# Four-layer message-passing graph network with attention, convolution and tensor-product edge layers

A Trainium2 kernel in raw Bass, and a series of changes to it. Each change is traced through the code, then its result is given.

The kernel keeps node features `x` and sums `acc` in SBUF and alternates node phases, seven tiles of 128 nodes per round, with edge passes over 220 groups of four chunk items. In an edge pass SP loads indices and edge data into four slots, G gathers source rows from a DRAM table, and V builds one-hot matrices `sel`. PE multiplies `sel` with the messages into banks 0 to 3, and V adds those banks into the tile of `acc` that `tile_of` names. `pipeline` issues the stages with lags: eight steps unrolled with integer numbers, a `Fori` loop with register-held numbers, then a tail. Explicit semaphores order everything: thresholds grow with the group or round number, and each `Phase` clears its semaphores between two all-engine barriers.

## The inputs

The reference program's inputs, by name, type and shape:

~~~text
x: float32 [6250, 128]
src: int32 [106250]
dst: int32 [106250]
edge_attr_3: float32 [106250, 3]
edge_attr_64: float32 [106250, 64]
edge_weight: float32 [106250]
L0_gnn_virt_h: float32 [1, 128]
L0_gnn_virt_edge_index: int32 [2, 1]
L0_gnn_Wq: float32 [128, 128]
L0_gnn_bq: float32 [128]
L0_gnn_Wk: float32 [128, 128]
L0_gnn_bk: float32 [128]
L0_gnn_Wv: float32 [128, 128]
L0_gnn_bv: float32 [128]
L1_gnn_W1n: float32 [128, 128]
L1_gnn_b1n: float32 [128]
L1_gnn_W2n: float32 [128, 128]
L1_gnn_b2n: float32 [128]
L1_gnn_W1e: float32 [64, 128]
L1_gnn_b1e: float32 [128]
L1_gnn_W2e: float32 [128, 128]
L1_gnn_b2e: float32 [128]
L1_gnn_gin_eps: float32 []
L1_gnn_rms_w: float32 [128]
L2_gnn_W_up0: float32 [32, 32]
L2_gnn_W_up1: float32 [32, 32]
L2_gnn_mlp_w0: float32 [8, 64]
L2_gnn_mlp_b0: float32 [64]
L2_gnn_mlp_w1: float32 [64, 64]
L2_gnn_mlp_b1: float32 [64]
L2_gnn_mlp_w2: float32 [64, 128]
L2_gnn_mlp_b2: float32 [128]
L2_gnn_W_out0: float32 [64, 32]
L2_gnn_W_out1: float32 [64, 32]
L3_gnn_W_src: float32 [128, 128]
L3_gnn_b_src: float32 [128]
L3_gnn_W_dst: float32 [128, 128]
L3_gnn_b_dst: float32 [128]
L3_gnn_W_v: float32 [128, 128]
L3_gnn_b_v: float32 [128]
~~~

## The kernel

This version passes the check below. Parts that the changes do not touch are left out, as marked.

~~~python
from contextlib import ExitStack
import concourse.bass as bass
from concourse import mybir
P = 128
N_NODES = 6250
N_EDGES = 106250
D = 128
N_TILES = -(-N_NODES // P)
N_CHUNKS = -(-N_EDGES // P)
GROUP = 4
SLOTS = 4
N_GROUPS = -(-(N_CHUNKS + N_TILES - 1) // (GROUP * SLOTS)) * SLOTS
N_ITEMS = GROUP * N_GROUPS
ITEM_TILES = -(-N_ITEMS // P)
ITEMS_PAD = ITEM_TILES * P
BLOCK = 7
N_BLOCKS = N_TILES // BLOCK
assert N_BLOCKS * BLOCK == N_TILES
FULL_TILES = N_NODES // P
REST = N_NODES - FULL_TILES * P
HEADS0, HDIM0 = 8, 16
ED = 64
MUL, NB, RH = 32, 8, 64
SQ3 = 3.0 ** 0.5
AVG = 16.0
FAR = 1 << 20
LOW = -3.0e38
LN_EPS = 1e-5
RMS_EPS = 1.1920929e-07
F32 = mybir.dt.float32
I32 = mybir.dt.int32
ALU = mybir.AluOpType
ACT = mybir.ActivationFunctionType
AX = mybir.AxisListType
DVE_ENGINE = mybir.EngineType.DVE
PE_ENGINE = mybir.EngineType.PE
SP_ENGINE = mybir.EngineType.SP
ds = bass.ds
CLIPPED = "the setup clips tiles and chunks to their tables"
# ... lines 40 to 43 left out
ACC_W = max(W0, W1, W2, W3)
class Counter:
    def __init__(self, sem, by=1):
        self.sem, self.by, self.at, self.per, self.round = sem, by, 0, 0, 0
    def did(self, instruction):
        instruction.then_inc(self.sem, self.by)
        self.at += self.by
        return self, self.at
def wait(engine, *marks):
    last = {}
    for counter, at in marks:
        last[counter] = max(at, last.get(counter, 0))
    for counter, at in last.items():
        engine.wait_ge(counter.sem, counter.round * counter.per + at)
def rounds(nc, counters, engines, n, body, ready):
    for c in counters:
        c.at = c.per = c.round = 0
# ... lines 61 to 63 left out
    with nc.Fori(1, n) as b:
        for c in counters:
            c.round, c.at = b, 0
        for e in engines:
            for c in counters:
                if c.per:
                    e.wait_ge(c.sem, b * c.per)
            e.wait_ge(ready, 1)
        body(b)
    for c in counters:
        assert c.at == c.per
class Phase(ExitStack):
    def __init__(self, nc, tag):
        super().__init__()
        self.nc, self.tag, self.sems = nc, tag, []
    def sb(self, name, shape, dt=F32):
        return self.enter_context(self.nc.sbuf_tensor(f"{self.tag}_{name}", shape, dt))
    def sem(self, name):
        self.sems.append(self.nc.alloc_semaphore(f"{self.tag}_{name}"))
        return self.sems[-1]
    def end(self):
        self.nc.all_engine_barrier()
        self.nc.clear_and_free_semaphores(self.sems)
        self.nc.all_engine_barrier()
class Group:
    def __init__(self, i, slot):
        self.i, self.slot, self.n = i, slot, i * SLOTS + slot
        self.r2 = slot % 2
        self.old = lambda k: not isinstance(self.n, int) or self.n >= k
def pipeline(nc, stages):
    depth = max(lag for lag, _ in stages)
    assert depth <= SLOTS
    def step(i, v):
        for lag, fn in stages:
            u = v - lag
            g = Group(i + u // SLOTS, u % SLOTS)
            if isinstance(g.n, int) and not 0 <= g.n < N_GROUPS:
                continue
            fn(g)
    for s in range(2 * SLOTS):
        step(s // SLOTS, s % SLOTS)
    with nc.Fori(2, N_GROUPS // SLOTS) as i:
        for v in range(SLOTS):
            step(i, v)
    for s in range(N_GROUPS, N_GROUPS + depth):
        step(s // SLOTS, s % SLOTS)
def build(nc, a):
    PE, V, A, G, SP = nc.tensor, nc.vector, nc.scalar, nc.gpsimd, nc.sync
    ENGINES = (PE, V, A, G, SP)
    root = ExitStack()
    def dram(name, shape, dt=F32):
        return nc.dram_tensor(name, shape, dt).ap()
# ... lines 116 to 120 left out
    rhat_d = dram("rhat_d", [P, ITEMS_PAD, 3])
    reset_d = dram("reset_d", [ITEMS_PAD // GROUP, GROUP * P])
    emb_d = dram("emb_d", [ITEMS_PAD // 2, NB, 2, P])
    kv_t = dram("kv_t", [N_TILES * P, 2 * D])
    x1_t = dram("x1_t", [N_TILES * P, D + 1])
    up_t = dram("up_t", [N_TILES * P, D])
    fs_t = dram("fs_t", [N_TILES * P, D])
    fsv_t = dram("fsv_t", [N_TILES * P, 2 * D])
    def by_tile(table):
        return table.rearrange("(t p) d -> p t d", p=P)
    carrier = {e: e.alloc_register(f"carrier{n}") for n, e in enumerate((G, A))}
    def carry(engine):
        engine.reg_alu(carrier[engine], carrier[engine], 0, ALU.mult)
    def sb(ctx, name, shape, dt=F32):
        return ctx.enter_context(nc.sbuf_tensor(name, shape, dt))
    x = sb(root, "x", [P, N_TILES, D])
    acc = sb(root, "acc", [P, N_TILES, ACC_W])
    ident = sb(root, "ident", [P, P])
    node_iota = sb(root, "node_iota", [P, P])
    ones_row = sb(root, "ones_row", [1, P])
    tile_of = sb(root, "tile_of", [1, ITEMS_PAD], I32)
    bank = [root.enter_context(nc.psum_tensor(f"bank{i}", [P, 512], F32)) for i in range(8)]
    def counters(ctx):
        return lambda name, by=1: Counter(ctx.sem(name), by)
# ... lines 145 to 326 left out
    def node_phase(tag, body, weights=()):
        with Phase(nc, tag) as ctx:
            k = NodePhase(ctx)
            k.load(weights(ctx, k) if weights else [])
            body_fn = body(ctx, k)
            V.memset(k.small[:], 0.0).then_inc(k.ready, 1)
            V.wait_ge(k.ready, 1)
            rounds(nc, k.all, (PE, V, A), N_BLOCKS, body_fn, k.ready)
            for e in ENGINES:
                for c in k.all:
                    e.wait_ge(c.sem, c.per * N_BLOCKS)
            ctx.end()
    class NodePhase:
        def __init__(self, ctx):
            self.ctx, self.sb, self.ready = ctx, ctx.sb, ctx.sem("ready")
            make = counters(ctx)
            self.pe, self.v, self.act = make("pe"), make("v"), make("act")
            self.out = make("out", 16)
            self.w = make("w", 16)
            self.prep = make("prep")
            self.all = [self.pe, self.v, self.act, self.out]
            self.small = ctx.sb("small", [P, 4, BLOCK])
            self.square = ctx.sb("square", [P, BLOCK, D])
        def load(self, pairs):
            for to, of in pairs:
                self.w.did(SP.dma_start(to, of))
            if pairs:
                for e in ENGINES:
                    wait(e, (self.w, self.w.at))
        def prepare(self, engine, instruction):
            wait(engine, self.prep.did(instruction))
        def prepared(self):
            for e in ENGINES:
                wait(e, (self.prep, self.prep.at))
        def transpose(self, of, to, ready, banks):
            wait(PE, *ready)
            done = []
            for n, (lo, hi) in enumerate(((0, 4), (4, BLOCK))):
                for j in range(lo, hi):
                    m = PE.transpose(bank[banks[n]][:, (j - lo) * P:(j - lo + 1) * P], of[:, j, :], ident[:])
                m = self.pe.did(m)
                wait(A, m)
                done.append(self.act.did(A.activation(
                    to[:, lo:hi, :], bank[banks[n]][:, 0:(hi - lo) * P].rearrange("p (t d) -> p t d", d=P),
                    ACT.Copy)))
            return done
        def project(self, pairs, ready, banks):
            wait(PE, *ready)
            out = []
            for n, (lo, hi) in enumerate(((0, 4), (4, BLOCK))):
                for j in range(lo, hi):
                    for k, (xt, w) in enumerate(pairs):
                        m = PE.matmul(bank[banks[n]][:, (j - lo) * P:(j - lo + 1) * P], xt[:, j, :], w,
                                      start=(k == 0), stop=(k == len(pairs) - 1))
                out.append((slice(lo, hi), bank[banks[n]][:, 0:(hi - lo) * P].rearrange("p (t d) -> p t d", d=P),
                            self.pe.did(m)))
            return out
        def moment(self, of, ready, eps, col):
            wait(A, *ready)
            m = self.act.did(A.activation(self.square[:], of, ACT.Square))
            wait(V, m)
# ... lines 388 to 395 left out
            return m
        def layernorm(self, z, to, ready):
            wait(V, *ready)
            m = self.v.did(V.tensor_reduce(self.small[:, 0, :], z, AX.X, ALU.add))
            wait(V, m)
            m = self.v.did(V.tensor_scalar(self.small[:, 0, :], self.small[:, 0, :], 1.0 / D, None, ALU.mult))
            wait(V, m)
            m = self.v.did(V.tensor_tensor(z, z, spread(self.small[:, 0, :]), ALU.subtract))
            m = self.moment(z, [m], LN_EPS, 1)
            wait(V, m)
            return self.v.did(V.tensor_tensor(to, z, spread(self.small[:, 1, :]), ALU.mult))
    def spread(col, width=D):
        return col.unsqueeze(2).to_broadcast([P, col.shape[1], width])
    def tiles_of(row):
        return row.unsqueeze(1).to_broadcast([P, BLOCK, row.shape[1]])
    def vec_row(v):
        return v.rearrange("(a n) -> a n", a=1).to_broadcast([P, v.shape[0]])
    def vec_col(v):
        return v.rearrange("(n a) -> n a", a=1)
    def project0(queries):
        def weights(ctx, k):
            k.wqkv, k.bqkv = k.sb("w3", [P, 3 * D]), k.sb("b3", [P, 3 * D])
            pairs = []
            for n, name in enumerate(("k", "v", "q")):
                pairs.append((k.wqkv[:, n * D:(n + 1) * D], a[f"L0_gnn_W{name}"]))
                pairs.append((k.bqkv[:, n * D:(n + 1) * D], vec_row(a[f"L0_gnn_b{name}"])))
            return pairs
        def make(ctx, k):
            xin, xt, kv = k.sb("xin", [P, BLOCK, D]), k.sb("xt", [P, BLOCK, D]), k.sb("kv", [P, BLOCK, 2 * D])
            def body(b):
                own = ds(b * BLOCK, BLOCK)
                m = k.act.did(A.activation(xin[:], x[:, own, :], ACT.Copy))
                ready = k.transpose(xin, xt, [m], (0, 1))
                done = project3(k, xt, ready, k.wqkv, k.bqkv, kv, queries[:, own, :])
                wait(SP, *done)
                k.out.did(SP.dma_start(by_tile(kv_t)[:, own, :], kv[:]))
            return body
        node_phase("proj0", make, weights)
    def project3(k, xt, ready, w, bias, first, rest):
        wait(PE, *ready)
        done = []
        for j in range(BLOCK):
            b = 2 + j % 6
            if j >= 6:
                wait(PE, done[2 * (j - 6) + 1])
            m = k.pe.did(PE.matmul(bank[b][:, 0:3 * D], xt[:, j, :], w[:], start=True, stop=True))
            wait(V, m)
            done.append(k.v.did(V.tensor_tensor(first[:, j, :], bank[b][:, 0:2 * D], bias[:, 0:2 * D], ALU.add)))
            done.append(k.v.did(V.tensor_tensor(rest[:, j, :], bank[b][:, 2 * D:3 * D], bias[:, 2 * D:3 * D],
                                                ALU.add)))
        return done
    def after0(inv_root_deg):
        def make(ctx, k):
            z, t1 = k.sb("z", [P, BLOCK, D]), k.sb("t1", [P, BLOCK, D + 1])
            zs = k.sb("zs", [P, 2, BLOCK, HEADS0])
            def body(b):
# ... lines 452 to 461 left out
                for j in range(BLOCK):
                    m = k.v.did(V.tensor_tensor(
                        z[:, j, :].rearrange("p (h c) -> p h c", h=HEADS0),
                        acc[:, ds(b * BLOCK + j, 1), 0:D].rearrange("p a (h c) -> p (a h) c", h=HEADS0),
                        spread(zs[:, 1, j, :], HDIM0), ALU.mult))
                wait(V, m, mi)
                m = k.v.did(V.tensor_tensor(z[:], z[:], x[:, own, :], ALU.add))
                m = k.layernorm(z[:], x[:, own, :], [m])
                wait(V, m)
                k.v.did(V.tensor_tensor(t1[:, :, 0:D], x[:, own, :], spread(k.small[:, 2, :]), ALU.mult))
                m = k.v.did(V.tensor_copy(t1[:, :, D:D + 1], k.small[:, 2, :].unsqueeze(2)))
                wait(SP, m)
                k.out.did(SP.dma_start(by_tile(x1_t)[:, own, :], t1[:]))
            return body
        node_phase("after0", make)
    def after1(inv_root_deg):
        def weights(ctx, k):
            k.w2e, k.w1n, k.w2n, k.up = (k.sb(n, [P, D]) for n in ("w2e", "w1n", "w2n", "up"))
# ... lines 480 to 490 left out
        def make(ctx, k):
# ... lines 492 to 495 left out
            def body(b):
# ... lines 497 to 506 left out
                for part, ps, done in k.project([(ht, k.w2e[:])], ready, (2, 3)):
                    wait(V, m, done)
                    ms = k.v.did(V.tensor_tensor(z[:, part, :], z[:, part, :], ps, ALU.add))
                wait(V, ms)
# ... lines 511 to 514 left out
                ready = k.transpose(h, ht, [m], (0, 1))
                wait(PE, *ready)
                hid = []
                for n, (lo, hi) in enumerate(((0, 4), (4, BLOCK))):
# ... lines 519 to 523 left out
                m = None
                for part, ps, done in k.project([(h, k.w2n[:])], hid, (2, 3)):
                    wait(V, done)
                    ms = k.v.did(V.tensor_tensor(z[:, part, :], ps, x1[:, part, :], ALU.add))
                wait(V, ms)
# ... lines 529 to 531 left out
                m = k.v.did(V.tensor_tensor(z[:], z[:], spread(k.small[:, 2, :]), ALU.mult))
                wait(V, m)
                m = k.v.did(V.tensor_tensor(z[:], z[:], tiles_of(k.rms[:]), ALU.mult))
                wait(V, m)
                m = k.v.did(V.tensor_tensor(z[:], z[:], x1[:], ALU.add))
                m = k.layernorm(z[:], h[:], [m])
                wait(A, m)
                carry(A)
                mx = k.act.did(A.activation(x[:, own, :], h[:], ACT.Copy))
                ready = k.transpose(h, ht, [m], (0, 1))
                out = []
                for part, ps, done in k.project([(ht, k.up[:])], ready, (2, 3)):
                    wait(V, done)
                    out.append(k.v.did(V.tensor_copy(t2[:, part, :], ps)))
                wait(SP, *out)
                k.out.did(SP.dma_start(by_tile(up_t)[:, own, :], t2[:]))
            return body
        node_phase("after1", make, weights)
    def after2(at_dst):
        def weights(ctx, k):
            k.raw = k.sb("raw", [P, 2, MUL])
# ... lines 553 to 563 left out
        def make(ctx, k):
# ... lines 565 to 573 left out
            def body(b):
                own = ds(b * BLOCK, BLOCK)
                m = k.act.did(A.activation(h[:], acc[:, own, 0:D], ACT.Copy))
                mb = k.act.did(A.activation(z[:], acc[:, own, D:2 * D], ACT.Copy))
                ready = k.transpose(h, ht, [m], (0, 1)) + k.transpose(z, ht2, [mb], (2, 3))
                for part, ps, done in k.project([(ht, k.wo[:, 0, :]), (ht2, k.wo[:, 1, :])], ready, (4, 5)):
                    wait(V, done)
                    m = k.v.did(V.tensor_tensor(z[:, part, :], ps, x[:, ds(b * BLOCK + part.start,
                                                                         part.stop - part.start), :], ALU.add))
                m = k.layernorm(z[:], h[:], [m])
                wait(A, m)
                carry(A)
                k.act.did(A.activation(x[:, own, :], h[:], ACT.Copy))
                ready = k.transpose(h, xt, [m], (0, 1))
                done = project3(k, xt, ready, k.w3, k.b3, t3, at_dst[:, own, 0:D])
                wait(SP, *done)
                k.out.did(SP.dma_start(by_tile(fsv_t)[:, own, :], t3[:]))
                k.out.did(SP.dma_start(by_tile(fs_t)[:, own, :], t3[:, :, 0:D]))
            return body
        node_phase("after2", make, weights)
    def maxima(at_dst):
        def make(ctx, k):
            s, r = k.sb("s", [P, BLOCK, D]), k.sb("r", [P, BLOCK, D])
            def body(b):
                own = ds(b * BLOCK, BLOCK)
                m = k.v.did(V.tensor_tensor(s[:], acc[:, own, 0:D], at_dst[:, own, 0:D], ALU.add))
                wait(A, m)
                m = k.act.did(A.activation(r[:], s[:], ACT.Relu, scale=0.8))
                wait(V, m)
                k.v.did(V.scalar_tensor_tensor(out=at_dst[:, own, D:2 * D], in0=s[:], scalar=0.2, in1=r[:],
                                               op0=ALU.mult, op1=ALU.add))
            return body
        node_phase("maxima", make)
    def after3():
        def make(ctx, k):
            z, s, y = (k.sb(n, [P, BLOCK, D]) for n in ("z", "s", "y"))
            def body(b):
                own = ds(b * BLOCK, BLOCK)
                m = k.v.did(V.tensor_scalar(s[:], acc[:, own, D:2 * D], 1e-30, None, ALU.max))
                wait(V, m)
                m = k.v.did(V.reciprocal(z[:], s[:]))
                wait(V, m)
                m = k.v.did(V.tensor_tensor(z[:], z[:], acc[:, own, 0:D], ALU.mult))
                wait(V, m)
                m = k.v.did(V.tensor_tensor(z[:], z[:], x[:, own, :], ALU.add))
                m = k.layernorm(z[:], y[:], [m])
                wait(A, m)
                carry(A)
                k.act.did(A.activation(x[:, own, :], y[:], ACT.Copy))
            return body
        node_phase("after3", make)
        with nc.semaphore("written") as written:
            SP.dma_start(a["out"][0:FULL_TILES * P, :].rearrange("(t p) d -> p t d", p=P),
                         x[:, 0:FULL_TILES, :]).then_inc(written, 16)
            SP.dma_start(a["out"][FULL_TILES * P:N_NODES, :], x[0:REST, FULL_TILES, :]).then_inc(written, 16)
            SP.wait_ge(written, 32)
    class EdgePass:
        def __init__(self, ctx, table, width, sums, local, fixed=()):
            self.ctx, self.sb, self.sem, self.table, self.sums = ctx, ctx.sb, ctx.sem, table, sums
            self.src = self.sb("src", [P, N_ITEMS], I32)
            self.local = self.sb("local", [P, N_ITEMS])
            self.index = self.sb("index", [P, SLOTS, GROUP], I32)
            self.rows = self.sb("rows", [P, SLOTS, GROUP, width])
            self.sel = self.sb("sel", [P, SLOTS, GROUP, P])
            self.s_index = [self.sem(f"index{u}") for u in range(SLOTS)]
            self.s_rows = [self.sem(f"rows{u}") for u in range(SLOTS)]
            self.s_sel = self.sem("sel")
            self.s_sums = self.sem("sums")
            self.s_added = self.sem("added")
            self.s_load = self.sem("load")
            self.loads = 0
            self.zeroed = self.sem("zeroed")
            self.load([(self.src[:], src_d[:, 0:N_ITEMS]), (self.local[:], local[:, 0:N_ITEMS])] + list(fixed))
            G.memset(acc[:, :, 0:sums], 0.0).then_inc(self.zeroed, 1)
            V.wait_ge(self.zeroed, 1)
        def load(self, pairs):
            for to, of in pairs:
                SP.dma_start(to, of).then_inc(self.s_load, 16)
                self.loads += 16
            for e in ENGINES:
                e.wait_ge(self.s_load, self.loads)
        def gather(self, g, s_free, per=1):
            u = g.slot
            if g.old(SLOTS):
                SP.wait_ge(self.s_rows[u], g.i * 64)
            SP.dma_start(self.index[:, u, :], self.src[:, ds(g.n * GROUP, GROUP)]).then_inc(self.s_index[u], 16)
            G.wait_ge(self.s_index[u], (g.i + 1) * 16)
            if g.old(SLOTS):
                G.wait_ge(s_free, (g.n - (SLOTS - 1)) * per)
            carry(G)
            for i in range(GROUP):
                G.indirect_dma_start(out=self.rows[:, u, i, :], out_offset=None, in_=self.table,
                                     in_offset=bass.IndirectOffsetOnAxis(ap=self.index[:, u, i:i + 1], axis=0)
                                     ).then_inc(self.s_rows[u], 16)
        def have_rows(self, engine, g):
            engine.wait_ge(self.s_rows[g.slot], (g.i + 1) * 64)
        def select(self, g):
            if g.old(SLOTS):
                V.wait_ge(self.s_sums, (g.n - (SLOTS - 1)) * GROUP)
            for i in range(GROUP):
                m = V.tensor_scalar(self.sel[:, g.slot, i, :], node_iota[:],
                                    self.local[:, ds(g.n * GROUP + i, 1)], None, ALU.is_equal)
            m.then_inc(self.s_sel, 1)
        def scatter(self, g, parts):
            for i in range(GROUP):
                if g.old(1):
                    PE.wait_ge(self.s_added, (g.n - 1) * GROUP + i + 1)
                for at, rows in parts(i):
                    m = PE.matmul(bank[i][:, at:at + rows.shape[1]], self.sel[:, g.slot, i, :], rows,
                                  start=True, stop=True)
                m.then_inc(self.s_sums, 1)
        def add(self, g):
            tiles = self.tiles(g, DVE_ENGINE)
            for i in range(GROUP):
                V.wait_ge(self.s_sums, g.n * GROUP + i + 1)
                if i or g.old(1):
                    V.wait_ge(self.s_added, g.n * GROUP + i)
                to = acc[:, ds(tiles[i], 1), 0:self.sums]
                V.tensor_tensor(to, to, bank[i][:, 0:self.sums].unsqueeze(1), ALU.add).then_inc(self.s_added, 1)
        def tiles(self, g, engine):
            _, tiles = nc.values_load_multi_w_load_instructions(
                tile_of[0:1, ds(g.n * GROUP, GROUP)], engines=(engine,), min_val=0, max_val=N_TILES - 1,
                skip_runtime_bounds_check_because=CLIPPED)
            return tiles
        def run(self, stages):
            pipeline(nc, stages)
            for e in ENGINES:
                e.wait_ge(self.s_added, N_ITEMS)
            self.ctx.end()
    class Turned:
        def __init__(self, ps, n_bank):
            self.ps, self.bank = ps, n_bank
            self.sel_t = ps.sb("sel_t", [P, 2, GROUP, P])
            self.s_t = ps.sem("t")
            self.s_copied = ps.sem("copied")
        def turn(self, g, s_used):
            PE.wait_ge(self.ps.s_sel, g.n + 1)
            if g.old(1):
                PE.wait_ge(self.s_copied, g.n)
            for i in range(GROUP):
                m = PE.transpose(bank[self.bank][:, i * P:(i + 1) * P], self.ps.sel[:, g.slot, i, :], ident[:])
            m.then_inc(self.s_t, 1)
            A.wait_ge(self.s_t, g.n + 1)
            if g.old(2):
                A.wait_ge(s_used, g.n - 1)
            A.activation(self.sel_t[:, g.r2].rearrange("p i e -> p (i e)"), bank[self.bank][:], ACT.Copy
                         ).then_inc(self.s_copied, 1)
    def quad(b, width=P):
        return bank[b][:, 0:GROUP * width].rearrange("p (i d) -> p i d", i=GROUP)
    def edges0(queries):
        with Phase(nc, "e0") as ctx:
            ps = EdgePass(ctx, kv_t, 2 * D, W0, local_d)
            turned = Turned(ps, 4)
            B_Q, B_S = 5, 6
# ... lines 728 to 737 left out
            def gather(g):
                ps.gather(g, s_msg)
            def front(g):
                ps.select(g)
                turned.turn(g, s_q)
            def scores(g):
# ... lines 744 to 754 left out
                if g.old(1):
                    V.wait_ge(s_dots, g.n)
                V.tensor_tensor(prod[:], ps.rows[:, g.slot, :, 0:D], quad(B_Q), ALU.mult).then_inc(s_prod, 1)
                V.wait_ge(s_prod, g.n + 1)
                if g.old(1):
# ... lines 760 to 767 left out
                if g.old(1):
                    A.wait_ge(s_msg, g.n)
                A.activation(score, clip[:], ACT.Exp, scale=0.25).then_inc(s_score, 1)
                if g.old(2):
                    A.wait_ge(ps.s_sums, (g.n - 1) * GROUP)
                A.activation(msg[:, g.r2, :, D:D + HEADS0], clip[:].rearrange("p (i h) -> p i h", i=GROUP),
                             ACT.Exp, scale=0.25).then_inc(s_score, 1)
            def sums(g):
                PE.wait_ge(s_msg, g.n + 1)
                ps.scatter(g, lambda i: [(0, msg[:, g.r2, i, :])])
                ps.add(g)
            def message(g):
                V.wait_ge(s_score, 2 * (g.n + 1))
                for i in range(GROUP):
                    m = V.tensor_tensor(msg[:, g.r2, i, 0:D].rearrange("p (h c) -> p h c", c=HDIM0),
                                        ps.rows[:, g.slot, i, D:2 * D].rearrange("p (h c) -> p h c", c=HDIM0),
                                        spread(score[:, i * HEADS0:(i + 1) * HEADS0], HDIM0), ALU.mult)
                m.then_inc(s_msg, 1)
            ps.run([(0, gather), (0, front), (1, scores), (2, sums), (1, message)])
    def edges1():
        with Phase(nc, "e1") as ctx:
# ... lines 789 to 796 left out
            s_attr = [ps.sem(f"attr{u}") for u in range(SLOTS)]
            s_h, s_relu, ones = ps.sem("h"), ps.sem("relu"), ps.sem("ones")
            B_H = (4, 5)
            V.memset(attr[ED:ED + 1, :, :, :], 1.0).then_inc(ones, 1)
            PE.wait_ge(ones, 1)
            def gather(g):
                ps.gather(g, ps.s_sums, GROUP)
                u = g.slot
                _, chunks = nc.values_load_multi_w_load_instructions(
                    chunk_of[0:1, ds(g.n * GROUP, GROUP)], engines=(SP_ENGINE,), min_val=0, max_val=N_CHUNKS - 1,
                    skip_runtime_bounds_check_because=CLIPPED)
                if g.old(SLOTS):
                    SP.wait_ge(s_h, g.n - (SLOTS - 1))
                for i in range(GROUP):
                    SP.dma_start(attr[0:ED, u, i, :], a["attr_rows"][ds(chunks[i], 1), :, :]
                                 .rearrange("a k e -> (a k) e")).then_inc(s_attr[u], 16)
            def hidden(g):
                ps.select(g)
                PE.wait_ge(s_attr[g.slot], (g.i + 1) * 64)
                if g.old(2):
                    PE.wait_ge(s_relu, (g.n - 1) * GROUP)
                for i in range(GROUP):
                    m = PE.matmul(bank[B_H[g.r2]][:, i * P:(i + 1) * P], attr[:, g.slot, i, :], w1[:],
                                  start=True, stop=True)
                m.then_inc(s_h, 1)
                A.wait_ge(s_h, g.n + 1)
                ps.have_rows(A, g)
                if g.old(2):
                    A.wait_ge(ps.s_sums, (g.n - 1) * GROUP)
                for i in range(GROUP):
                    A.activation(hid[:, g.r2, i, :], bank[B_H[g.r2]][:, i * P:(i + 1) * P], ACT.Relu,
                                 scale=ps.rows[:, g.slot, i, D:D + 1]).then_inc(s_relu, 1)
            def sums(g):
                PE.wait_ge(s_relu, (g.n + 1) * GROUP)
                PE.wait_ge(ps.s_sel, g.n + 1)
                ps.have_rows(PE, g)
                ps.scatter(g, lambda i: [(0, ps.rows[:, g.slot, i, :]), (D + 1, hid[:, g.r2, i, :])])
                ps.add(g)
            ps.run([(0, gather), (0, hidden), (1, sums)])
    def edges2():
        with Phase(nc, "e2") as ctx:
# ... lines 838 to 860 left out
            msg = ps.sb("msg", [P, 2, GROUP, W2])
            s_emb = [ps.sem(f"emb{n}") for n in range(SLOTS)]
            s_h1, s_silu1, s_h2, s_silu2, s_w, s_dir = (ps.sem(n) for n in
                                                        ("h1", "silu1", "h2", "silu2", "w", "dir"))
            s_w1ss, s_u_c, s_u, s_msg, ones = (ps.sem(n) for n in ("w1ss", "u_c", "u", "msg", "ones"))
            B_H1, B_H2, B_W, B_DIR = 4, 5, 6, 7
            V.memset(h2[RH:RH + 1, :, :], 1.0).then_inc(ones, 1)
            PE.wait_ge(ones, 1)
            def gather(g):
                ps.gather(g, s_msg)
                if g.old(SLOTS):
                    SP.wait_ge(s_h1, g.n - (SLOTS - 1))
                SP.dma_start(emb[:, g.slot, :],
                             emb_d[ds(g.n * 2, 2), :, :, :].rearrange("a j b e -> (a j) (b e)")
                             ).then_inc(s_emb[g.slot], 16)
            def hidden1(g):
                PE.wait_ge(s_emb[g.slot], (g.i + 1) * 16)
                if g.old(1):
                    PE.wait_ge(s_silu1, g.n)
                PE.matmul(bank[B_H1][:, 0:2 * P], w0[:], emb[:, g.slot, :], start=True, stop=True
                          ).then_inc(s_h1, 1)
                A.wait_ge(s_h1, g.n + 1)
                if g.old(2):
                    A.wait_ge(s_h2, g.n - 1)
                A.activation(h1[:, g.r2, :], bank[B_H1][:, 0:2 * P], ACT.Silu, bias=b0[:]).then_inc(s_silu1, 1)
            def hidden2(g):
                PE.wait_ge(s_silu1, g.n + 1)
                if g.old(1):
                    PE.wait_ge(s_silu2, g.n)
                for h in range(2):
                    m = PE.matmul(bank[B_H2][0:RH, h * 2 * P:(h + 1) * 2 * P], w1[:, h, :], h1[:, g.r2, :], start=True, stop=True)
                m.then_inc(s_h2, 1)
                A.wait_ge(s_h2, g.n + 1)
                if g.old(2):
                    A.wait_ge(s_w, g.n - 1)
                A.activation(h2[0:RH, g.r2, :], bank[B_H2][0:RH, :], ACT.Silu, bias=b1[:]).then_inc(s_silu2, 1)
            def messages(g):
                ps.select(g)
                PE.wait_ge(s_silu2, g.n + 1)
                if g.old(1):
                    PE.wait_ge(s_msg, g.n)
                for i in range(GROUP):
                    m = PE.matmul(bank[B_W][:, i * P:(i + 1) * P], h2[:, g.r2, i * P:(i + 1) * P], w2[:],
                                  start=True, stop=True)
                m.then_inc(s_w, 1)
                w = quad(B_W)
                to = msg[:, g.r2]
                rows = ps.rows[:, g.slot]
                ss, vv = rows[:, :, 0:MUL], rows[:, :, MUL:].rearrange("p i (c k) -> p i c k", c=3)
                turned_to = to[:, :, 2 * MUL:].rearrange("p i (c s k) -> p i c s k", c=3, s=2)
                direction = bank[B_DIR][:, 0:GROUP * 3].rearrange("p (i c) -> p i c", c=3).unsqueeze(3) \
                    .to_broadcast([P, GROUP, 3, MUL])
                def thrice(t):
                    return t.unsqueeze(2).to_broadcast([P, GROUP, 3, MUL])
                if g.old(1):
                    V.wait_ge(s_msg, g.n)
                V.tensor_scalar(bank[B_DIR][:, 0:GROUP * 3], rhat[:, ds(g.n * GROUP, GROUP), :]
                                .rearrange("p i c -> p (i c)"), 1.0, None, ALU.mult).then_inc(s_dir, 1)
                ps.have_rows(V, g)
                V.wait_ge(s_w, g.n + 1)
                V.wait_ge(s_dir, g.n + 1)
                if g.old(2):
                    V.wait_ge(ps.s_sums, (g.n - 1) * GROUP)
                V.tensor_tensor(w1ss[:], w[:, :, MUL:2 * MUL], ss, ALU.mult).then_inc(s_w1ss, 1)
                V.tensor_tensor(u_c[:], vv, direction, ALU.mult).then_inc(s_u_c, 1)
                V.tensor_tensor(to[:, :, 0:MUL], w[:, :, 0:MUL], ss, ALU.mult)
                V.wait_ge(s_u_c, g.n + 1)
                V.tensor_reduce(u[:], u_c[:].rearrange("p i c k -> p i k c"), AX.X, ALU.add).then_inc(s_u, 1)
                V.wait_ge(s_w1ss, g.n + 1)
                V.tensor_tensor(turned_to[:, :, :, 0, :], thrice(w1ss[:]), direction, ALU.mult)
                V.tensor_tensor(turned_to[:, :, :, 1, :], thrice(w[:, :, 2 * MUL:3 * MUL]), vv, ALU.mult)
                V.wait_ge(s_u, g.n + 1)
                V.tensor_tensor(to[:, :, MUL:2 * MUL], w[:, :, 3 * MUL:], u[:], ALU.mult).then_inc(s_msg, 1)
            def sums(g):
                PE.wait_ge(s_msg, g.n + 1)
                PE.wait_ge(ps.s_sel, g.n + 1)
                ps.scatter(g, lambda i: [(0, msg[:, g.r2, i, :])])
                ps.add(g)
            ps.run([(0, gather), (3, sums), (0, hidden1), (1, hidden2), (2, messages)])
    def edges3_max():
        with Phase(nc, "e3m") as ctx:
            ps = EdgePass(ctx, fs_t, D, D, local_last_d)
            reset = ps.sb("reset", [P, SLOTS, GROUP * P])
            run = ps.sb("run", [P, 2, GROUP * P])
            back = ps.sb("back", [P, 2, GROUP, P])
            s_reset = [ps.sem(f"reset{u}") for u in range(SLOTS)]
            s_f, s_run, s_b, s_back, start = (ps.sem(n) for n in ("f", "run", "b", "back", "start"))
            B_F, B_B = (4, 5), (6, 7)
            V.memset(run[:], LOW).then_inc(start, 1)
            V.wait_ge(start, 1)
            def gather(g):
                ps.gather(g, s_f)
                if g.old(SLOTS):
                    SP.wait_ge(s_run, g.n - (SLOTS - 1))
                SP.dma_start(reset[:, g.slot, :], reset_d[ds(g.n, 1), :].to_broadcast([P, GROUP * P])
                             ).then_inc(s_reset[g.slot], 16)
            def forward(g):
                ps.have_rows(PE, g)
                if g.old(2):
                    PE.wait_ge(s_run, g.n - 1)
                for i in range(GROUP):
                    m = PE.transpose(bank[B_F[g.r2]][:, i * P:(i + 1) * P], ps.rows[:, g.slot, i, :], ident[:])
                m.then_inc(s_f, 1)
                ps.select(g)
                V.wait_ge(s_f, g.n + 1)
                V.wait_ge(s_reset[g.slot], (g.i + 1) * 16)
                if g.old(1):
                    V.wait_ge(s_run, g.n)
                if g.old(2):
                    V.wait_ge(s_b, g.n - 1)
                V.tensor_tensor_scan(run[:, g.r2, :], reset[:, g.slot, :], bank[B_F[g.r2]][:],
                                     run[:, 1 - g.r2, GROUP * P - 1:GROUP * P], ALU.add, ALU.max
                                     ).then_inc(s_run, 1)
            def backward(g):
# ... lines 975 to 982 left out
                if g.old(2):
                    A.wait_ge(ps.s_sums, (g.n - 1) * GROUP)
                A.activation(back[:, g.r2].rearrange("p i d -> p (i d)"), bank[B_B[g.r2]][:], ACT.Copy
                             ).then_inc(s_back, 1)
            def sums(g):
                PE.wait_ge(s_back, g.n + 1)
                PE.wait_ge(ps.s_sel, g.n + 1)
                ps.scatter(g, lambda i: [(0, back[:, g.r2, i, :])])
                ps.add(g)
            ps.run([(0, gather), (0, forward), (1, backward), (2, sums)])
    def edges3(at_dst):
        with Phase(nc, "e3") as ctx:
            ps = EdgePass(ctx, fsv_t, 2 * D, W3, local_d)
            turned = Turned(ps, 4)
            B_A, B_M, B_E = 5, 6, 7
# ... lines 998 to 1002 left out
            def gather(g):
                if g.old(SLOTS):
                    G.wait_ge(s_a, g.n - (SLOTS - 1))
                ps.gather(g, s_msg)
            def front(g):
                ps.select(g)
                turned.turn(g, s_a)
            def scores(g):
# ... lines 1011 to 1036 left out
                if g.old(1):
                    A.wait_ge(s_msg, g.n)
                A.activation(quad(B_E), diff[:], ACT.Exp).then_inc(s_exp, 1)
                if g.old(2):
                    A.wait_ge(ps.s_sums, (g.n - 1) * GROUP)
                A.activation(msg[:, g.r2, :, D:2 * D], diff[:], ACT.Exp).then_inc(s_exp, 1)
            def sums(g):
                PE.wait_ge(s_msg, g.n + 1)
                ps.scatter(g, lambda i: [(0, msg[:, g.r2, i, :])])
                ps.add(g)
            def message(g):
                V.wait_ge(s_exp, 2 * (g.n + 1))
                V.tensor_tensor(msg[:, g.r2, :, 0:D], ps.rows[:, g.slot, :, D:2 * D], quad(B_E), ALU.mult
                                ).then_inc(s_msg, 1)
            ps.run([(0, gather), (0, front), (1, scores), (2, sums), (1, message)])
    with root:
        setup()
        with nc.sbuf_tensor("queries", [P, N_TILES, D], F32) as queries:
            project0(queries)
            edges0(queries)
        with nc.sbuf_tensor("inv_root_deg", [P, N_TILES], F32) as inv_root_deg:
# ... lines 1058 to 1061 left out
        with nc.sbuf_tensor("at_dst", [P, N_TILES, 2 * D], F32) as at_dst:
# ... lines 1063 to 1067 left out
_WEIGHTS = ["L0_gnn_Wq", "L0_gnn_bq", "L0_gnn_Wk", "L0_gnn_bk", "L0_gnn_Wv", "L0_gnn_bv",
# ... lines 1069 to 1072 left out
def kernel(**inputs):
# ... lines 1074 to 1079 left out
    def chunks(v, fill):
        v = np.concatenate([v, np.full((pad,) + v.shape[1:], fill, v.dtype)])
        return v.reshape((N_CHUNKS, P) + v.shape[1:])
# ... lines 1083 to 1098 left out
    aps = {name: nc.dram_tensor(f"in_{name}", v.shape, _mybir.dt.from_np(v.dtype), kind="ExternalInput").ap()
           for name, v in arrays.items()}
    aps["out"] = nc.dram_tensor("out_x", (N_NODES, D), F32, kind="ExternalOutput").ap()
# ... lines 1102 to 1105 left out
~~~

## The check

Each version is built for the chip and then run in the instruction-level simulator with its race detector on. The run must end, and the outputs must be finite and agree with the reference within bounds. A version can fail by a data race (a PSUM bank conflict among them), a semaphore race, a deadlock, NaN or inf, wrong values, a read of memory that it has not written, or a refusal by the build. The simulator fills memory that was never written with NaN and refuses most reads of bytes that still belong to an earlier tile.

## Change 1, to the kernel above

~~~diff
--- before.py
+++ after.py
@@ -870,7 +870,7 @@
                 ps.gather(g, s_msg)
                 if g.old(SLOTS):
                     SP.wait_ge(s_h1, g.n - (SLOTS - 1))
-                SP.dma_start(emb[:, g.slot, :],
+                    SP.dma_start(emb[:, g.slot, :],
                              emb_d[ds(g.n * 2, 2), :, :, :].rearrange("a j b e -> (a j) (b e)")
                              ).then_inc(s_emb[g.slot], 16)
             def hidden1(g):
~~~

In edges2's gather, the DMA that fills emb moves under `if g.old(SLOTS):`, so that it is issued only where SP also waits on s_h1. Two things are to be checked: whether s_emb[g.slot] reaches the `(g.i + 1) * 16` that hidden1 waits for in every group, and whether each slot of emb is written before the B_H1 matmul reads it.

`Group.old` is false for an integer `n` below `k`, and `pipeline` calls gather for groups 0 to 7 with integers. With `SLOTS = 4`, gather therefore issues no emb transfer for groups 0 to 3. `s_emb[0]` is first raised by group 4, whose `g.i` is 1, while hidden1 of group 0 already asks for `(0 + 1) * 16`, which is 16. Each slot serves 55 groups and now has 54 transfers, so the last wait of 880 faces 864. The count is one transfer short from group 0 on.

PE opens the pipeline with hidden1(0), because sums is skipped at a negative group. It stops at `PE.wait_ge(s_emb[g.slot], (g.i + 1) * 16)`, ahead of the B_H1 matmul that raises `s_h1`.

SP sends the index loads of groups 0 to 3. G's gathers for them have no `s_free` wait, so `s_rows[0]` reaches 64 and SP enters group 4. It then waits for `s_h1` to reach 4 - 3 = 1 before the first emb transfer. PE needs that transfer, SP needs PE's matmul, and group 0's data never reaches `emb[:, 0, :]`.

Verdict: it deadlocks.

Result: the version deadlocked.

~~~text
DeadlockException: Deadlock detected!
simulate(): machine quiescent with 12 timeline(s) still parked — deadlock:
  Core 0: SP waits for PE, PE waits for SP.
  The program has branches, so an instruction said to be still to come may never run.
  Core 0: SP is stuck at I-5927 (DMACopy, kernel.py:873): e2_h1 (Sem118) is 0 and must be >= 1. PE I-5728 (Matmult, kernel.py:880) would add 1, but PE is stuck at it; 11 more instructions would add to it.
  Core 0: PE is stuck at I-5728 (Matmult, kernel.py:880): e2_emb0 (Sem114) is 0 and must be >= 16. SP I-5927 (DMACopy, kernel.py:873) would add 16, but SP is stuck at it; 1 more instruction would add to it.
[cut]
~~~

## Change 2, to the kernel above

~~~diff
--- before.py
+++ after.py
@@ -952,7 +952,7 @@
                 ps.gather(g, s_f)
                 if g.old(SLOTS):
                     SP.wait_ge(s_run, g.n - (SLOTS - 1))
-                SP.dma_start(reset[:, g.slot, :], reset_d[ds(g.n, 1), :].to_broadcast([P, GROUP * P])
+                    SP.dma_start(reset[:, g.slot, :], reset_d[ds(g.n, 1), :].to_broadcast([P, GROUP * P])
                              ).then_inc(s_reset[g.slot], 16)
             def forward(g):
                 ps.have_rows(PE, g)
~~~

In edges3_max's gather, the DMA that fills reset moves under `if g.old(SLOTS):`, beside SP's wait on s_run. Two things are to be checked: whether every slot of reset holds its own group's row when forward's tensor_tensor_scan reads it, and whether s_reset[g.slot] reaches the `(g.i + 1) * 16` that V waits for in every group, the first SLOTS included.

`if g.old(SLOTS):` is false for the integer groups 0, 1, 2 and 3, which are the first users of the four slots. The only printed writer of `reset` is the transfer that now stands under that test. Slot 0 would first receive row 4 of `reset_d`, from group 4, and nothing brings row 0. No slot holds its own row for its first group. The scan of group 0 stands behind a wait on V, so that wait comes before any wrong read.

For group 0, G's four gathers raise `s_rows[0]` to 64, PE transposes the rows and raises `s_f` to 1, and V fills `sel`. V then stops at `V.wait_ge(s_reset[g.slot], (g.i + 1) * 16)`, which asks for 16 while `s_reset[0]` is 0.

Only SP can raise it, first in group 4. There SP passes the `s_rows[0]` wait of 64, sends the index load, and waits for `s_run` to reach 4 - 3 = 1. The first increment of `s_run` comes from the `tensor_tensor_scan` of group 0, behind V's wait. V waits for SP's transfer and SP waits for V's scan, so neither advances.

Verdict: it deadlocks.

Result: the version deadlocked.

~~~text
DeadlockException: Deadlock detected!
simulate(): machine quiescent with 20 timeline(s) still parked — deadlock:
  core 0 I-8023: parked on SemWait { wait: SyncWait { sync_type: semaphore, id: 113, ant_name: Some("e3m_reset0"), wait_mode: sem_ge_imm, wait_value: Some(16), wait_reg: None }, receive_overhead_ns: 7 }
  core 0 I-8044: parked on DeviceAcquire { device: Engine { engine: DVE, component: WAIT_STAGE }, role: OTHER, parts: DeviceParts { mask: 65535, mode: 0 } }
  core 0 I-8045: parked on DeviceAcquire { device: Engine { engine: DVE, component: WAIT_STAGE }, role: OTHER, parts: DeviceParts { mask: 65535, mode: 0 } }
  core 0 I-8046: parked on DeviceAcquire { device: Engine { engine: DVE, component: WAIT_STAGE }, role: OTHER, parts: DeviceParts { mask: 65535, mode: 0 } }
[cut]
~~~

## Change 3, to the kernel above

~~~diff
--- before.py
+++ after.py
@@ -128,9 +128,6 @@
     fsv_t = dram("fsv_t", [N_TILES * P, 2 * D])
     def by_tile(table):
         return table.rearrange("(t p) d -> p t d", p=P)
-    carrier = {e: e.alloc_register(f"carrier{n}") for n, e in enumerate((G, A))}
-    def carry(engine):
-        engine.reg_alu(carrier[engine], carrier[engine], 0, ALU.mult)
     def sb(ctx, name, shape, dt=F32):
         return ctx.enter_context(nc.sbuf_tensor(name, shape, dt))
     x = sb(root, "x", [P, N_TILES, D])
@@ -358,6 +355,9 @@
         def prepared(self):
             for e in ENGINES:
                 wait(e, (self.prep, self.prep.at))
+        def then(self, engine, *marks):
+            wait(engine, *marks)
+            engine.wait_ge(self.ready, 1)
         def transpose(self, of, to, ready, banks):
             wait(PE, *ready)
             done = []
@@ -427,7 +427,7 @@
                 m = k.act.did(A.activation(xin[:], x[:, own, :], ACT.Copy))
                 ready = k.transpose(xin, xt, [m], (0, 1))
                 done = project3(k, xt, ready, k.wqkv, k.bqkv, kv, queries[:, own, :])
-                wait(SP, *done)
+                k.then(SP, *done)
                 k.out.did(SP.dma_start(by_tile(kv_t)[:, own, :], kv[:]))
             return body
         node_phase("proj0", make, weights)
@@ -470,7 +470,7 @@
                 wait(V, m)
                 k.v.did(V.tensor_tensor(t1[:, :, 0:D], x[:, own, :], spread(k.small[:, 2, :]), ALU.mult))
                 m = k.v.did(V.tensor_copy(t1[:, :, D:D + 1], k.small[:, 2, :].unsqueeze(2)))
-                wait(SP, m)
+                k.then(SP, m)
                 k.out.did(SP.dma_start(by_tile(x1_t)[:, own, :], t1[:]))
             return body
         node_phase("after0", make)
@@ -535,15 +535,14 @@
                 wait(V, m)
                 m = k.v.did(V.tensor_tensor(z[:], z[:], x1[:], ALU.add))
                 m = k.layernorm(z[:], h[:], [m])
-                wait(A, m)
-                carry(A)
+                k.then(A, m)
                 mx = k.act.did(A.activation(x[:, own, :], h[:], ACT.Copy))
                 ready = k.transpose(h, ht, [m], (0, 1))
                 out = []
                 for part, ps, done in k.project([(ht, k.up[:])], ready, (2, 3)):
                     wait(V, done)
                     out.append(k.v.did(V.tensor_copy(t2[:, part, :], ps)))
-                wait(SP, *out)
+                k.then(SP, *out)
                 k.out.did(SP.dma_start(by_tile(up_t)[:, own, :], t2[:]))
             return body
         node_phase("after1", make, weights)
@@ -581,12 +580,11 @@
                     m = k.v.did(V.tensor_tensor(z[:, part, :], ps, x[:, ds(b * BLOCK + part.start,
                                                                          part.stop - part.start), :], ALU.add))
                 m = k.layernorm(z[:], h[:], [m])
-                wait(A, m)
-                carry(A)
+                k.then(A, m)
                 k.act.did(A.activation(x[:, own, :], h[:], ACT.Copy))
                 ready = k.transpose(h, xt, [m], (0, 1))
                 done = project3(k, xt, ready, k.w3, k.b3, t3, at_dst[:, own, 0:D])
-                wait(SP, *done)
+                k.then(SP, *done)
                 k.out.did(SP.dma_start(by_tile(fsv_t)[:, own, :], t3[:]))
                 k.out.did(SP.dma_start(by_tile(fs_t)[:, own, :], t3[:, :, 0:D]))
             return body
@@ -617,8 +615,7 @@
                 wait(V, m)
                 m = k.v.did(V.tensor_tensor(z[:], z[:], x[:, own, :], ALU.add))
                 m = k.layernorm(z[:], y[:], [m])
-                wait(A, m)
-                carry(A)
+                k.then(A, m)
                 k.act.did(A.activation(x[:, own, :], y[:], ACT.Copy))
             return body
         node_phase("after3", make)
@@ -652,15 +649,18 @@
                 self.loads += 16
             for e in ENGINES:
                 e.wait_ge(self.s_load, self.loads)
+        def loaded(self, engine):
+            engine.wait_ge(self.s_load, self.loads)
         def gather(self, g, s_free, per=1):
             u = g.slot
             if g.old(SLOTS):
                 SP.wait_ge(self.s_rows[u], g.i * 64)
+                self.loaded(SP)
             SP.dma_start(self.index[:, u, :], self.src[:, ds(g.n * GROUP, GROUP)]).then_inc(self.s_index[u], 16)
             G.wait_ge(self.s_index[u], (g.i + 1) * 16)
             if g.old(SLOTS):
                 G.wait_ge(s_free, (g.n - (SLOTS - 1)) * per)
-            carry(G)
+            self.loaded(G)
             for i in range(GROUP):
                 G.indirect_dma_start(out=self.rows[:, u, i, :], out_offset=None, in_=self.table,
                                      in_offset=bass.IndirectOffsetOnAxis(ap=self.index[:, u, i:i + 1], axis=0)
@@ -802,11 +802,12 @@
             def gather(g):
                 ps.gather(g, ps.s_sums, GROUP)
                 u = g.slot
+                if g.old(SLOTS):
+                    SP.wait_ge(s_h, g.n - (SLOTS - 1))
+                ps.loaded(SP)
                 _, chunks = nc.values_load_multi_w_load_instructions(
                     chunk_of[0:1, ds(g.n * GROUP, GROUP)], engines=(SP_ENGINE,), min_val=0, max_val=N_CHUNKS - 1,
                     skip_runtime_bounds_check_because=CLIPPED)
-                if g.old(SLOTS):
-                    SP.wait_ge(s_h, g.n - (SLOTS - 1))
                 for i in range(GROUP):
                     SP.dma_start(attr[0:ED, u, i, :], a["attr_rows"][ds(chunks[i], 1), :, :]
                                  .rearrange("a k e -> (a k) e")).then_inc(s_attr[u], 16)
~~~

The change removes the carry register operation, puts constant waits on ready or s_load in its place and at further SP sites, and moves edges1's s_h wait above its chunk_of load. Two things are to be checked: whether the build accepts each register-addressed instruction after the waits now before it, and whether ready and s_load hold the awaited values throughout their phases.

`rounds` gives A the register-valued `e.wait_ge(c.sem, b * c.per)`, then `e.wait_ge(ready, 1)`, and project0's body opens with `A.activation(xin[:], x[:, own, :], ACT.Copy)`. `k.then(A, m)` builds that sequence again: register-valued wait, constant wait, register-addressed activation, with the register now in the destination, as it was behind `carry(A)`. SP's transfers already follow register-valued waits in the kernel. G's `indirect_dma_start` addresses `rows` by the Python integer `u` and takes its indices from SBUF, and the wait beside it is now constant. The attr transfers follow the chunk_of load directly, a sequence the kernel already has for groups 0 to 3. The removed `reg_alu` only zeroed a private register. SP still passes the same `s_h` threshold before overwriting attr, and that count needs only groups whose transfers SP issued earlier.

`V.memset(k.small[:], 0.0).then_inc(k.ready, 1)` precedes `rounds`, which itself waits for 1 in every round of its `Fori`, so waiting consumes nothing. `load` adds 16 per transfer to both `s_load` and `self.loads`, and all five ENGINES wait for that total before `run`. `Phase.end` clears semaphores only after a barrier. Both values hold throughout.

Verdict: it passes the check.

Result: the version passed the check.
